# A change to a kernel

A Trainium2 kernel in raw Bass. Each change is traced through the code before it is run; then its result is given, and at the end why.

## The inputs

From the reference program:

~~~python
kernel_name = 'mk_flamingo_gated_d1_seqx_r8_330a80'
~~~

The reference program's inputs, by name, type and shape:

~~~text
x: float32 [8, 128, 128]
ctx_1024: float32 [8, 128, 128]
g_xattn: float32 [1]
g_ffn: float32 [1]
L0_xattn_Wq: float32 [128, 128]
L0_xattn_Wk: float32 [128, 128]
L0_xattn_Wv: float32 [128, 128]
L0_xattn_Wo: float32 [128, 128]
L0_ffn_ln_gamma: float32 [128]
L0_ffn_ln_beta: float32 [128]
L0_ffn_router_w: float32 [8, 128]
L0_ffn_gate_up_w: float32 [8, 768, 128]
L0_ffn_down_w: float32 [8, 128, 384]
L0_ffn_shared_gate_up_w: float32 [256, 128]
L0_ffn_shared_down_w: float32 [128, 128]
~~~

## The kernel

This version passes the check below. Parts that the changes do not touch are left out, as marked.

~~~python
import concourse.bass as bass
from concourse import mybir
from contextlib import ExitStack
B, T, D = 8, 128, 128
H, HD = 16, 8
SETS, ROWS = 4, 4
COPIES = 3
E, F = 8, 384
FC = F // T
SF = 128
PAIRS = 2 * B * T
TILES = PAIRS // T + E - 1
TT = TILES + 1
HALF = B * T // 2
UNITS = SETS * B
EPS = 1e-5
GU, DN = 2 * F, FC * D
CREDIT = 16
SKIP = 4096.0
WQ, WK, WV, WO, WSG, WSU, WSD, WR = 0, 128, 256, 384, 512, 640, 768, 896
WSMALL = WR + E
C_ID, C_LT, C_CM, C_SL, C_TL = 0, 128, 256, 384, 512
C_LQ, C_LK, C_EW, C_J, C_PK, C_TK, C_ON = 536, 537, 538, 546, 554, 570, 586
CONST = 588
def gated_layer(nc, x_h, ctxT_h, vec_h, wsmall_h, wgu_h, wdn_h, const_h, out_h):
    f32, f32r, bf16, i32 = mybir.dt.float32, mybir.dt.float32r, mybir.dt.bfloat16, mybir.dt.int32
    ALU, ACT, AX = mybir.AluOpType, mybir.ActivationFunctionType, mybir.AxisListType.X
    ctx = ExitStack()
    with ctx:
        def sb(name, shape, dt=f32):
            return ctx.enter_context(nc.sbuf_tensor(name, shape, dt))
        def sem(name):
            return ctx.enter_context(nc.semaphore(name))
        norm_d = nc.dram_tensor("norm_d", (B * T, D), f32, kind="Internal").ap()
        y_d = nc.dram_tensor("y_d", (PAIRS, D), f32, kind="Internal").ap()
        X = sb("X", [T, B * D])
        cT = sb("cT", [D, 2, T])
        vec = sb("vec", [T, 2 * D + 2])
        wsm = sb("wsm", [D, WSMALL])
        wstk = sb("wstk", [D, 2, SETS, 4 * 32])
        cst = sb("cst", [T, CONST])
        identb = sb("identb", [T, T], bf16)
        ltb = sb("ltb", [T, T], bf16)
        maskb = sb("maskb", [T, SETS, T], bf16)
        onesb = sb("onesb", [T, T], bf16)
        onesr = sb("onesr", [T, T], f32r)
        slotb = sb("slotb", [T, T], bf16)
        tg = sb("tg", [T, 2])
        st1 = sb("st1", [T, B, 6])
# ... lines 50 to 53 left out
        xn = sb("xn", [T, 2, D])
        xT = sb("xT", [D, T])
        tq = sb("tq", [T, SETS, T], f32r)
        tk = sb("tk", [T, SETS, T], f32r)
        qS = sb("qS", [T, 2, SETS, T], f32r)
        kS = sb("kS", [T, 2, SETS, ROWS, T], f32r)
        V = sb("V", [T, 2, H, HD + 1])
        nm = sb("nm", [T, 4, SETS])
        R = sb("R", [T, 2, SETS, T], f32r)
        P = sb("P", [T, 4, SETS, T])
        rec = sb("rec", [T, H])
        att = sb("att", [T, D])
        aT = sb("aT", [D, T])
        X2 = sb("X2", [T, B * D])
        x2 = sb("x2", [T, 2, D])
        st2 = sb("st2", [T, 2, 6])
        mv2 = sb("mv2", [T, 2, 2])
        ve2 = sb("ve2", [T, 2])
        r2 = sb("r2", [T, 2])
        ng = sb("ng", [T, D])
        nr = sb("nr", [T, 2, D])
        NT = sb("NT", [D, B * T])
        wst = sb("wst", [D, 2, GU])
        WH = sb("WH", [D, E * GU], f32r)
        WL = sb("WL", [D, E * GU], f32r)
        WD = sb("WD", [D, E * DN])
# ... lines 80 to 85 left out
        M = sb("M", [T, 2, B, E])
# ... lines 87 to 92 left out
        base = sb("base", [T, E])
# ... lines 94 to 117 left out
        XG = sb("XG", [T, 4, D])
# ... lines 119 to 123 left out
        Y = sb("Y", [T, 2, D])
        YG = sb("YG", [T, B, 2, D])
        out_sb = sb("out_sb", [T, B, D])
        bank = [ctx.enter_context(nc.psum_tensor(f"bank{n}", [128, 512], f32)) for n in range(8)]
        Sb, Tb, Ob, Qb, Kb, Mi = bank[0:2], bank[2:4], bank[4], bank[5], bank[6], bank[7]
        def sems(name, n):
            return [sem(f"{name}{m}") for m in range(n)]
        ld_small, ld_const, ld_vec, ld_d = (sem("ld_" + n) for n in ("small", "const", "vec", "d"))
        ld_x, ld_c, ld_w, st_n, ld_y = (sems(n, 2) for n in ("ld_x", "ld_c", "ld_w", "st_n", "ld_y"))
        pe_S, pe_T, pe_PV, v_max, p_R, p_mask, a_exp = (
            sems(n, SETS) for n in ("pe_S", "pe_T", "pe_PV", "v_max", "p_R", "p_mask", "a_exp"))
        pe_xT, pe_q, pe_k, pe_v, pe_aT, pe_wo, pe_nT = (sem("pe_" + n) for n in ("xT", "q", "k", "v", "aT", "wo", "nT"))
        v_xn, v_q, v_k, v_rec, v_att, v_x2, v_st2, v_mv2, v_ve2, v_ng, v_n, v_wl = (
            sem("v_" + n) for n in ("xn", "q", "k", "rec", "att", "x2", "st2", "mv2", "ve2", "ng", "n", "wl"))
        a_xT, a_tq, a_tk, a_v, a_aT, a_nT, a_x2, a_wh = (
            sem("a_" + n) for n in ("xT", "tq", "tk", "v", "aT", "nT", "x2", "wh"))
        p_r2 = sem("p_r2")
        v_setup, v_st1, v_ve1, p_set, p_r1, a_tg = (sem(n) for n in ("v_setup", "v_st1", "v_ve1", "p_set", "p_r1", "a_tg"))
        pe_lg, pe_rank, pe_tab, v_rt, a_ex, a_e2, v_ready = (
            sem(n) for n in ("pe_lg", "pe_rank", "pe_tab", "v_rt", "a_ex", "a_e2", "v_ready"))
        pe_sgu, pe_sy, a_ss, v_sh, v_x3 = (sem(n) for n in ("pe_sgu", "pe_sy", "a_ss", "v_sh", "v_x3"))
# ... lines 145 to 147 left out
        p_go, v_go = sem("p_go"), sem("v_go")
        v_f1, v_out, st_o = sem("v_f1"), sem("v_out"), sem("st_o")
        block = ctx.enter_context(nc.Block())
        def done(eng, list_, n, m, by=1):
            q, m = divmod(m, 4)
            if not isinstance(n, int) or n + q >= 0:
                eng.wait_ge(list_[m], (n + (q + 1)) * by)
        def unit_done(eng, list_, i, w):
            q, m = divmod(w, SETS)
            if not isinstance(i, int) or i + q >= 0:
                eng.wait_ge(list_[m], i + (q + 1))
        def seq_done(eng, s, i, c):
            if not isinstance(i, int) or i + c >= 0:
                eng.wait_ge(s, i + (c + 1))
        def load_done(eng, list_, i, c):
            q, m = divmod(c, 2)
            eng.wait_ge(list_[m], i * 8 + 16 * (q + 1))
        def has(i, c):
            return not isinstance(i, int) or 0 <= i + c < B
        def seq(b):
            return bass.ds(b * T, T)
        def over_pairs(eng, body):
            body(0)
            with eng.Fori(2, B - 3, 2) as i:
                body(i)
            body(B - 2)
        def over_tiles(eng, step):
            last = (TILES - 3) // 4
            for m in range(4):
                step(0, m)
            with eng.Fori(1, last) as n:
                for m in range(4):
                    step(n, m)
            for k in range(4 * last, TILES + 2):
                step(k // 4, k % 4)
        def tile_in(n, m):
            return not isinstance(n, int) or 0 <= 4 * n + m < TILES
        @block.sync
        def _(sp):
            def load_x(h):
                bs = slice(h * B // 2, (h + 1) * B // 2)
                sp.dma_start(X[:, :].rearrange("p (b d) -> p b d", b=B)[:, bs, :],
                             x_h.rearrange("(b p) d -> p b d", b=B)[:, bs, :]).then_inc(ld_x[h], 16)
            def load_c(b, c):
                sp.dma_start(cT[:, c, :], ctxT_h[:, seq(b)]).then_inc(ld_c[c], 16)
            def load_w(e, c):
                sp.dma_start(wst[:, c, :], wgu_h[bass.ds(e * D, D), :]).then_inc(ld_w[c], 16)
# ... lines 195 to 197 left out
            load_x(1)
            sp.dma_start(wsm[:, :], wsmall_h).then_inc(ld_small, 16)
            sp.dma_start(cst[:, :], const_h).then_inc(ld_const, 16)
            load_c(0, 0)
            load_c(1, 1)
            sp.dma_start(vec[:, :], vec_h.to_broadcast((T, 2 * D + 2))).then_inc(ld_vec, 16)
            load_w(0, 0)
            load_w(1, 1)
            sp.dma_start(WD[:, :], wdn_h).then_inc(ld_d, 16)
            def pair(i):
                for c in range(2):
                    b = i + c
                    if has(i, c + 2):
                        seq_done(sp, pe_v, i, c)
                        load_c(b + 2, c)
                    if has(i, c - 2):
                        seq_done(sp, v_n, i, c - 2)
                        sp.dma_start(norm_d[seq(b - 2), :], nr[:, c, :]).then_inc(st_n[c], 16)
                    if has(i, c + 2):
                        seq_done(sp, a_wh, i, c)
                        seq_done(sp, v_wl, i, c)
                        load_w(b + 2, c)
            over_pairs(sp, pair)
            for c in range(2):
                seq_done(sp, v_n, B - 2, c)
                sp.dma_start(norm_d[seq(B - 2 + c), :], nr[:, c, :]).then_inc(st_n[c], 16)
            for m in range(4):
                sp.wait_ge(sca[m], 16 * len(range(m, TILES, 4)))
            yv = y_d.rearrange("(b p k) d -> p b (k d)", b=B, k=2)
            for h in range(2):
                bs = slice(h * B // 2, (h + 1) * B // 2)
                sp.dma_start(YG[:, bs, :, :].rearrange("p b k d -> p b (k d)"), yv[:, bs, :]).then_inc(ld_y[h], 16)
            for h in range(2):
                bs = slice(h * B // 2, (h + 1) * B // 2)
                sp.wait_ge(v_out, (h + 1) * B // 2)
                sp.dma_start(out_h.rearrange("(b p) d -> p b d", b=B)[:, bs, :], out_sb[:, bs, :]).then_inc(st_o, 16)
            sp.wait_ge(st_o, 32)
        @block.gpsimd
        def _(pool):
            pool.memset(mhalf[:, :], -0.5).then_inc(p_set, 1)
            for c in range(2):
                pool.memset(kS[:, c].bitcast(f32), 0.0).then_inc(p_set, 1)
            pool.memset(V[:, :, :, HD:HD + 1], 1.0).then_inc(p_set, 1)
            pool.memset(Mb[:, B, :], 0.0).then_inc(p_set, 1)
            pool.wait_ge(p_set, 1)
            pool.wait_ge(v_ve1, 1)
            pool.tensor_tensor(r1[:, :], ve1[:, :], mhalf[:, :], ALU.pow).then_inc(p_r1, 1)
            def diag(i, w):
                unit_done(pool, v_max, i, w)
                unit_done(pool, pe_T, i, w - 2)
                pool.sem_inc(p_go, 1)
                pool.affine_select(out=R[:, w % 2], in_=nm[:, w % 4, :].unsqueeze(2).to_broadcast((T, ROWS, T)),
                                   pattern=[[0, ROWS], [-1, T]], compare_op=ALU.is_equal, fill=0.0, base=0,
                                   channel_multiplier=1).then_inc(p_R[w % 4], 1)
            def causal(i, w):
                unit_done(pool, a_exp, i, w)
                pool.sem_inc(p_go, 1)
                pool.affine_select(out=P[:, w % 4], in_=P[:, w % 4], pattern=[[0, ROWS], [1, T]],
                                   compare_op=ALU.is_ge, fill=0.0, base=0, channel_multiplier=-1).then_inc(p_mask[w % 4], 1)
            def rstd2(i, c):
                seq_done(pool, v_ve2, i, c)
                pool.tensor_tensor(r2[:, c % 2:c % 2 + 1], ve2[:, c % 2:c % 2 + 1], mhalf[:, 0:1], ALU.pow).then_inc(p_r2, 1)
            diag(0, 0)
            def pair(i):
                for w in range(8):
                    c, s = divmod(w, SETS)
                    if has(i, (w + 1) // SETS):
                        diag(i, w + 1)
                    if not isinstance(i, int) or 4 * i + w >= 1:
                        causal(i, w - 1)
                    if s == 0 and has(i, c - 2):
                        rstd2(i, c - 2)
            over_pairs(pool, pair)
            causal(B - 2, 7)
            rstd2(B - 2, 0)
            rstd2(B - 2, 1)
            pool.wait_ge(v_ready, 1)
            for c in range(2):
                pool.wait_ge(st_n[c], CREDIT + 16 * B // 2)
            def gather(n, m):
                done(pool, v_gi, n, m)
                done(pool, pe_gT, n, m - 4)
                pool.sem_inc(p_go, 1)
                pool.indirect_dma_start(XG[:, m % 4, :], None, norm_d, bass.IndirectOffsetOnAxis(gring[:, m % 4:m % 4 + 1], 0),
                                        bounds_check=B * T - 1, oob_is_err=False).then_inc(gat[m % 4], 16)
            def scatter(n, m):
                done(pool, v_si, n, m)
                done(pool, a_y, n, m)
                pool.sem_inc(p_go, 1)
                pool.indirect_dma_start(y_d, bass.IndirectOffsetOnAxis(sring[:, m % 2:m % 2 + 1], 0), Y[:, m % 2, :], None,
                                        bounds_check=PAIRS - 1, oob_is_err=False).then_inc(sca[m % 4], 16)
            for m in range(3):
                gather(0, m)
            def step(n, m):
                if tile_in(n, m + 3):
                    gather(n, m + 3)
                if tile_in(n, m - 2):
                    scatter(n, m - 2)
            over_tiles(pool, step)
        @block.scalar
        def _(act):
# ... lines 299 to 301 left out
            def x_out(i, c):
                seq_done(act, pe_xT, i, c)
                seq_done(act, pe_q, i, c - 1)
                act.activation(xT[:, :], Mi[:, 0:T], ACT.Copy).then_inc(a_xT, 1)
            def qkv(i, c):
                seq_done(act, pe_q, i, c)
                seq_done(act, v_q, i, c - 1)
                act.activation(tq[:, :, :], Qb[:, :].rearrange("p (s t) -> p s t", s=SETS), ACT.Copy,
                               scale=cst[:, C_LQ:C_LQ + 1]).then_inc(a_tq, 1)
                seq_done(act, pe_k, i, c)
                seq_done(act, v_k, i, c - 1)
                act.activation(tk[:, :, :], Kb[:, :].rearrange("p (s t) -> p s t", s=SETS), ACT.Copy,
                               scale=cst[:, C_LK:C_LK + 1]).then_inc(a_tk, 1)
                seq_done(act, pe_v, i, c)
                unit_done(act, pe_PV, i, SETS * (c - 1) - 1)
                act.activation(V[:, c % 2, :, 0:HD], Mi[:, 0:D].rearrange("p (h e) -> p h e", h=H), ACT.Copy)\
                   .then_inc(a_v, 1)
            def expo(i, w):
                unit_done(act, pe_T, i, w)
                unit_done(act, pe_PV, i, w - 4)
                act.activation(P[:, w % 4], Tb[w % 2][:, :].rearrange("p (j t) -> p j t", j=ROWS), ACT.Exp,
                               scale=HD ** -0.5).then_inc(a_exp[w % 4], 1)
            def att_out(i, c):
                seq_done(act, pe_aT, i, c)
                seq_done(act, pe_wo, i, c - 1)
                act.activation(aT[:, :], Mi[:, 0:T], ACT.Copy).then_inc(a_aT, 1)
            def keep(i, c):
                seq_done(act, v_x2, i, c)
                act.activation(X2[:, seq(i + c)], x2[:, c % 2, :], ACT.Copy).then_inc(a_x2, 1)
            def n_out(i, c):
                seq_done(act, pe_nT, i, c)
                act.activation(NT[:, seq(i + c)], Qb[:, 0:T], ACT.Copy).then_inc(a_nT, 1)
            def w_hi(i, c):
                load_done(act, ld_w, i, c)
                act.activation(WH[:, bass.ds((i + c) * GU, GU)], wst[:, c, :], ACT.Copy).then_inc(a_wh, 1)
            x_out(0, 0)
            qkv(0, 0)
            def pair(i):
                for w in range(8):
                    c, s = divmod(w, SETS)
                    if s == 0 and has(i, c + 1):
                        x_out(i, c + 1)
                    if s == 1 and has(i, c + 1):
                        qkv(i, c + 1)
                    if s == 2 and has(i, c - 2):
                        keep(i, c - 2)
                    if s == 3 and has(i, c - 1):
                        att_out(i, c - 1)
                    if s == 3 and has(i, c - 2):
                        n_out(i, c - 2)
                    expo(i, w)
                    if s == 2:
                        w_hi(i, c)
            over_pairs(act, pair)
            last = B - 2
            att_out(last, 1)
            keep(last, 0)
            n_out(last, 0)
            keep(last, 1)
            n_out(last, 1)
            act.wait_ge(v_rt, 2)
            act.activation(ex[:, :, :], lg[:, :, :], ACT.Exp).then_inc(a_ex, 1)
            act.wait_ge(v_rt, V_DP)
            act.activation(col["e2"][:, :], col["dp"][:, :], ACT.Exp).then_inc(a_e2, 1)
            for h in range(2):
                act.wait_ge(pe_sgu, 2 * h + 1)
                act.activation(sS[:, h * HALF:(h + 1) * HALF], bank[3 + h][:, :], ACT.Silu).then_inc(a_ss, 1)
            def tok_hi(n, m):
                done(act, pe_gT, n, m)
                done(act, pe_gu, n, m - 2)
                act.activation(gTh[:, m % 2, :], bank[4][:, 0:T], ACT.Copy).then_inc(a_gh[m % 4], 1)
            tok_hi(0, 0)
            def step(n, m):
                if tile_in(n, m - 1):
                    done(act, pe_hT, n, m - 1)
                    done(act, pe_y, n, m - 3)
                    act.activation(hT[:, (m - 1) % 2, :], bank[5 + (m - 1) % 2][:, 0:F], ACT.Copy).then_inc(a_hT[(m - 1) % 4], 1)
                if tile_in(n, m + 1):
                    tok_hi(n, m + 1)
                if tile_in(n, m - 2):
                    done(act, pe_y, n, m - 2)
                    done(act, sca, n, m - 4, 16)
                    act.activation(Y[:, m % 2, :], bank[7][:, 0:D], ACT.Copy).then_inc(a_y[(m - 2) % 4], 1)
                if tile_in(n, m):
                    done(act, pe_gu, n, m)
                    done(act, v_h, n, m - 2)
                    act.activation(gS[:, m % 2, :], bank[m % 2][:, 0:F], ACT.Silu).then_inc(a_s[m % 4], 1)
            over_tiles(act, step)
        @block.vector
        def _(dve):
# ... lines 392 to 398 left out
            dve.wait_ge(v_st1, 2 * B)
            dve.tensor_scalar(ve1[:, :], mv1[:, :, 1], EPS, None, ALU.add).then_inc(v_ve1, 1)
            for n in range(2):
                dve.memset(wstk[:, n], 0.0).then_inc(v_setup, 1)
            dve.wait_ge(ld_small, 16)
            dve.wait_ge(v_setup, 2)
            for n, o in ((0, WQ), (1, WK)):
                for r in range(COPIES):
                    d = wstk[:, n].rearrange("p s (j r e) -> p (s j) r e", j=ROWS, e=HD)
                    dve.tensor_copy(d[:, :, r, :], wsm[:, o:o + D].rearrange("p (h e) -> p h e", e=HD)).then_inc(v_setup, 1)
            dve.wait_ge(ld_const, 16)
            for dst, src in ((identb[:, :], C_ID), (ltb[:, :], C_LT), (slotb[:, :], C_SL)):
                dve.tensor_copy(dst, cst[:, src:src + T]).then_inc(v_setup, 1)
            dve.tensor_copy(maskb[:, :, :], cst[:, C_CM:C_CM + T].unsqueeze(1).to_broadcast((T, SETS, T))).then_inc(v_setup, 1)
            dve.tensor_copy(onesr[:, :], cst[:, C_ON:C_ON + 1].to_broadcast((T, T))).then_inc(v_setup, 1)
            dve.tensor_copy(onesb[:, :], cst[:, C_ON:C_ON + 1].to_broadcast((T, T))).then_inc(v_setup, 1)
            def normalise(i, c):
                seq_done(dve, pe_xT, i, c - 2)
                b = i + c
                dve.tensor_scalar(xn[:, c % 2, :], X[:, seq(b)], mv1[:, bass.ds(b, 1), 0], r1[:, bass.ds(b, 1)],
                                  ALU.subtract, ALU.mult).then_inc(v_xn, 1)
            def stack(i, c):
                seq_done(dve, a_tq, i, c)
                unit_done(dve, pe_T, i, SETS * (c - 1) - 1)
                dve.tensor_tensor(qS[:, c % 2], Qb[:, :].rearrange("p (s t) -> p s t", s=SETS), tq[:, :, :].bitcast(f32),
                                  ALU.subtract).then_inc(v_q, 1)
                seq_done(dve, a_tk, i, c)
                for j in range(ROWS):
                    r = slice(32 * j, 32 * j + 32)
                    last = dve.tensor_tensor(kS[r, c % 2, :, j, :], Kb[r, :].rearrange("p (s t) -> p s t", s=SETS),
                                             tk[r, :, :].bitcast(f32), ALU.subtract)
                last.then_inc(v_k, 1)
            def negmax(i, w):
                unit_done(dve, pe_S, i, w)
                unit_done(dve, p_R, i, w - 4)
                dve.tensor_reduce(nm[:, w % 4, :], Sb[w % 2][:, :].rearrange("p (j t) -> p j t", j=ROWS), AX, ALU.max,
                                  negate=True).then_inc(v_max[w % 4], 1)
            def weigh(i, c):
                o = Ob[:, 0:H * (HD + 1)].rearrange("p (h e) -> p h e", h=H)
                unit_done(dve, pe_PV, i, SETS * c + SETS - 1)
                dve.reciprocal(rec[:, :], o[:, :, HD]).then_inc(v_rec, 1)
                seq_done(dve, v_rec, i, c)
                seq_done(dve, pe_aT, i, c - 1)
                dve.tensor_tensor(att[:, :].rearrange("p (h e) -> p h e", h=H), o[:, :, 0:HD],
                                  rec[:, :].unsqueeze(2).to_broadcast((T, H, HD)), ALU.mult).then_inc(v_att, 1)
            def residual(i, c):
                b = i + c
                seq_done(dve, pe_wo, i, c)
                dve.scalar_tensor_tensor(x2[:, c % 2, :], Mi[:, 0:D], tg[:, 0:1], X[:, seq(b)], ALU.mult,
                                         ALU.add).then_inc(v_x2, 1)
                seq_done(dve, v_x2, i, c)
                dve.bn_stats(st2[:, c % 2, :], x2[:, c % 2, :]).then_inc(v_st2, 1)
                seq_done(dve, v_st2, i, c)
                dve.sem_inc(v_go, 1)
                dve.bn_aggr(mv2[:, c % 2, :], st2[:, c % 2, :]).then_inc(v_mv2, 1)
                seq_done(dve, v_mv2, i, c)
                dve.tensor_scalar(ve2[:, c % 2:c % 2 + 1], mv2[:, c % 2, 1:2], 1.0 + EPS, EPS * EPS, ALU.mult,
                                  ALU.add).then_inc(v_ve2, 1)
            def normed(i, c):
                q, m = divmod(c, 2)
                dve.wait_ge(st_n[m], i * 8 + 16 * (q + 1))
                dve.scalar_tensor_tensor(ng[:, :], x2[:, c % 2, :], mv2[:, c % 2, 0:1], vec[:, 0:D], ALU.subtract,
                                         ALU.mult).then_inc(v_ng, 1)
                seq_done(dve, v_ng, i, c)
                seq_done(dve, p_r2, i, c)
                dve.scalar_tensor_tensor(nr[:, c % 2, :], ng[:, :], r2[:, c % 2:c % 2 + 1], vec[:, D:2 * D], ALU.mult,
                                         ALU.add).then_inc(v_n, 1)
            def w_lo(i, c):
                e = bass.ds((i + c) * GU, GU)
                seq_done(dve, a_wh, i, c)
                dve.tensor_tensor(WL[:, e], wst[:, c, :], WH[:, e].bitcast(f32), ALU.subtract).then_inc(v_wl, 1)
            dve.wait_ge(p_r1, 1)
            normalise(0, 0)
            normalise(0, 1)
# ... lines 473 to 476 left out
            def pair(i):
                for w in range(8):
                    c, s = divmod(w, SETS)
                    if has(i, (w + 1) // SETS):
                        negmax(i, w + 1)
                    if s == 0 and has(i, c - 2):
                        residual(i, c - 2)
                    if s == 1 and has(i, c + 1):
                        stack(i, c + 1)
                    if s == 1 and has(i, c - 2):
                        normed(i, c - 2)
                    if s == 2 and has(i, c - 1):
                        weigh(i, c - 1)
                    if s == 2 and has(i, c + 2):
                        normalise(i, c + 2)
                    if s == 3:
                        w_lo(i, c)
            over_pairs(dve, pair)
            last = B - 2
            residual(last, 0)
# ... lines 497 to 501 left out
            def link(ins):
                steps[0] += 1
                ins.then_inc(v_rt, 1)
                dve.wait_ge(v_rt, steps[0])
            def wide(a):
                return a.unsqueeze(2).to_broadcast((T, B, E))
# ... lines 508 to 571 left out
            for h in range(2):
                hs = slice(h * HALF, (h + 1) * HALF)
                dve.wait_ge(a_ss, h + 1)
                dve.wait_ge(pe_sgu, 2 * h + 2)
                dve.tensor_tensor(sH[:, hs], sS[:, hs], bank[5 + h][:, :], ALU.mult).then_inc(v_sh, 1)
            for h in range(2):
                hs = slice(h * HALF, (h + 1) * HALF)
                dve.wait_ge(pe_sy, h + 1)
                dve.scalar_tensor_tensor(X2[:, hs], bank[h][:, :], tg[:, 1:2], X2[:, hs], ALU.mult, ALU.add).then_inc(v_x3, 1)
            def tok_lo(n, m):
                done(dve, a_gh, n, m)
                done(dve, pe_gu, n, m - 2)
                dve.tensor_tensor(gTl[:, m % 2, :], bank[4][:, 0:T], gTh[:, m % 2, :].bitcast(f32),
                                  ALU.subtract).then_inc(v_gl[m % 4], 1)
            def in_indices(n, m):
                done(dve, gat, n, m - 4, 16)
                dve.tensor_copy(gring[:, m % 4:m % 4 + 1], gtok[:, bass.ds(4 * n + m, 1)]).then_inc(v_gi[m % 4], 1)
            def out_indices(n, m):
                done(dve, sca, n, m - 2, 16)
                dve.tensor_copy(sring[:, m % 2:m % 2 + 1], sidx[:, bass.ds(4 * n + m, 1)]).then_inc(v_si[m % 4], 1)
# ... lines 592 to 594 left out
            def step(n, m):
                if tile_in(n, m + 3):
                    in_indices(n, m + 3)
                if tile_in(n, m - 2):
                    out_indices(n, m - 2)
                if tile_in(n, m + 1):
                    tok_lo(n, m + 1)
                if tile_in(n, m):
                    done(dve, a_s, n, m)
                    done(dve, pe_hT, n, m - 2)
                    dve.tensor_tensor(gH[:, m % 2, :], gS[:, m % 2, :], bank[2 + m % 2][:, 0:F], ALU.mult).then_inc(v_h[m % 4], 1)
# ... lines 606 to 621 left out
        def _(pe):
            ident = cst[:, C_ID:C_ID + T]
            def x_T(i, c):
                seq_done(pe, v_xn, i, c)
                seq_done(pe, a_v, i, c - 1)
                seq_done(pe, v_x2, i, c - 3)
                pe.transpose(Mi[:, 0:T], xn[:, c % 2, :], ident).then_inc(pe_xT, 1)
            def qkv(i, c):
                seq_done(pe, a_xT, i, c)
                for s in range(SETS):
                    last = pe.matmul(Qb[:, s * T:(s + 1) * T], wstk[:, 0, s, :], xT[:, :], start=True, stop=True)
                last.then_inc(pe_q, 1)
                load_done(pe, ld_c, i, c)
                seq_done(pe, v_k, i, c - 1)
                for s in range(SETS):
                    last = pe.matmul(Kb[:, s * T:(s + 1) * T], wstk[:, 1, s, :], cT[:, c % 2, :], start=True, stop=True)
                last.then_inc(pe_k, 1)
                pe.matmul(Mi[:, 0:D], cT[:, c % 2, :], wsm[:, WV:WV + D], start=True, stop=True).then_inc(pe_v, 1)
            def scores(i, w):
                c, s = divmod(w, SETS)
                if s == 0:
                    seq_done(pe, v_q, i, c)
                    seq_done(pe, v_k, i, c)
                unit_done(pe, v_max, i, w - 2)
                pe.matmul(Sb[w % 2][:, :], identb[:, :], maskb[:, :, :].rearrange("p s t -> p (s t)"), start=True, stop=False)
                pe.matmul(Sb[w % 2][:, :], qS[:, c % 2, s, :], kS[:, c % 2, s].rearrange("p j t -> p (j t)"), start=False,
                          stop=True).then_inc(pe_S[w % 4], 1)
            def scores_T(i, w):
                c, s = divmod(w, SETS)
                unit_done(pe, a_exp, i, w - 2)
                for j in range(ROWS):
                    pe.matmul(Tb[w % 2][:, j * T:(j + 1) * T], kS[:, c % 2, s, j, :], qS[:, c % 2, s, :], start=(j == 0), stop=False)
                unit_done(pe, p_R, i, w)
                pe.matmul(Tb[w % 2][:, :], onesr[:, :], R[:, w % 2].rearrange("p j t -> p (j t)"), start=False,
                          stop=True).then_inc(pe_T[w % 4], 1)
            def values(i, w):
                c, s = divmod(w, SETS)
                unit_done(pe, p_mask, i, w)
                if s == 0:
                    seq_done(pe, a_v, i, c)
                    seq_done(pe, v_att, i, c - 1)
                for j in range(ROWS):
                    h = ROWS * s + j
                    last = pe.matmul(Ob[:, h * (HD + 1):(h + 1) * (HD + 1)], P[:, w % 4, j, :], V[:, c % 2, h, :],
                                     start=(s == 0 and j == 0), stop=(s == SETS - 1 and j == ROWS - 1))
                last.then_inc(pe_PV[w % 4], 1)
            def att_T(i, c):
                seq_done(pe, v_att, i, c)
                pe.transpose(Mi[:, 0:T], att[:, :], ident).then_inc(pe_aT, 1)
            def out_proj(i, c):
                seq_done(pe, a_aT, i, c)
                pe.matmul(Mi[:, 0:D], aT[:, :], wsm[:, WO:WO + D], start=True, stop=True).then_inc(pe_wo, 1)
            def n_T(i, c):
                seq_done(pe, v_n, i, c)
                pe.transpose(Qb[:, 0:T], nr[:, c % 2, :], ident).then_inc(pe_nT, 1)
            pe.wait_ge(v_setup, 2 + 2 * COPIES + 6)
            x_T(0, 0)
            qkv(0, 0)
            pe.wait_ge(p_set, 4)
            scores(0, 0)
            def pair(i):
                for w in range(8):
                    c, s = divmod(w, SETS)
                    if has(i, (w + 1) // SETS):
                        scores(i, w + 1)
                    if not isinstance(i, int) or 4 * i + w >= 2:
                        values(i, w - 2)
                    if s == 0 and has(i, c + 1):
                        x_T(i, c + 1)
                    if s == 1 and has(i, c + 1):
                        qkv(i, c + 1)
                    if s == 3 and has(i, c - 2):
                        seq_done(pe, v_q, i, c + 1 if has(i, c + 1) else c)
                        n_T(i, c - 2)
                    scores_T(i, w)
                    if s == 2 and has(i, c - 1):
                        seq_done(pe, a_v, i, c + 1 if has(i, c + 1) else c)
                        att_T(i, c - 1)
                    if s == 3 and has(i, c - 1):
                        out_proj(i, c - 1)
            over_pairs(pe, pair)
            last = B - 2
            values(last, 6)
            values(last, 7)
            seq_done(pe, v_x2, last, 0)
            att_T(last, 1)
# ... lines 708 to 711 left out
            for b in range(B):
                pe.wait_ge(a_nT, b + 1)
                mm = pe.matmul(bank[0][:, b * E:(b + 1) * E], NT[:, b * T:(b + 1) * T], wsm[:, WR:WR + E], start=(b == 0),
                               stop=(b == B - 1))
# ... lines 716 to 737 left out
            def tok_T(n, m):
                done(pe, gat, n, m, 16)
                done(pe, v_gl, n, m - 1)
                pe.transpose(bank[4][:, 0:T], XG[:, m % 4, :], ident).then_inc(pe_gT[m % 4], 1)
            pe.wait_ge(v_x3, 2)
            pe.wait_ge(ld_d, 16)
            for c in range(2):
                pe.wait_ge(v_wl, E // 2)
            tok_T(0, 0)
            def step(n, m):
                k = 4 * n + m
                if tile_in(n, m):
                    e = pe.value_load(goff[0:1, bass.ds(k, 1)], min_val=0, max_val=(E - 1) * GU)
                    done(pe, a_gh, n, m)
                    done(pe, v_gl, n, m)
                    done(pe, a_s, n, m - 2)
                    done(pe, v_h, n, m - 2)
                    gh, gl = gTh[:, m % 2, :], gTl[:, m % 2, :]
                    for o, bk in ((0, bank[m % 2]), (F, bank[2 + m % 2])):
                        w = bass.ds(e + o, F)
                        pe.matmul(bk[:, 0:F], gh, WH[:, w], start=True, stop=False)
                        pe.matmul(bk[:, 0:F], gl, WH[:, w], start=False, stop=False)
                        last = pe.matmul(bk[:, 0:F], gh, WL[:, w], start=False, stop=True)
                    last.then_inc(pe_gu[m % 4], 1)
                if tile_in(n, m - 1):
                    done(pe, v_h, n, m - 1)
                    done(pe, a_hT, n, m - 3)
                    for f in range(FC):
                        last = pe.transpose(bank[5 + (m - 1) % 2][:, f * T:(f + 1) * T], gH[:, (m - 1) % 2, f * T:(f + 1) * T], ident)
                    last.then_inc(pe_hT[(m - 1) % 4], 1)
                if tile_in(n, m + 1):
                    tok_T(n, m + 1)
                if tile_in(n, m - 2):
                    e = pe.value_load(doff[0:1, bass.ds(k - 2, 1)], min_val=0, max_val=(E - 1) * DN)
                    done(pe, a_hT, n, m - 2)
                    done(pe, a_y, n, m - 3)
                    for f in range(FC):
                        last = pe.matmul(bank[7][:, 0:D], hT[:, m % 2, f * T:(f + 1) * T], WD[:, bass.ds(e + f * D, D)],
                                         start=(f == 0), stop=(f == FC - 1))
                    last.then_inc(pe_y[(m - 2) % 4], 1)
            over_tiles(pe, step)
V_MB = 5 + 5 + 6 + 1
V_DP = V_MB + 1
V_BV = V_DP + 6 + 3 + 4 + 2 + 2
def kernel(**inputs):
# ... lines 783 to 800 left out
    const[:, C_TK:C_TK + 2 * B] = 2 * T * _np.tile(_np.arange(B), 2)
# ... lines 802 to 817 left out
    for name, v in arrays.items():
        ins["in_" + name] = _np.ascontiguousarray(v)
        args.append(nc.dram_tensor("in_" + name, v.shape, _mybir.dt.from_np(v.dtype), kind="ExternalInput").ap())
    args.append(nc.dram_tensor("out", (B * T, D), _mybir.dt.float32, kind="ExternalOutput").ap())
# ... lines 822 to 825 left out
~~~

## The check

Each version is built for the chip and then run in the instruction-level simulator with its race detector on. The run must end, and the outputs must be finite and agree with the reference within bounds. A version can fail by a data race, a semaphore race, a deadlock, NaN or inf, wrong values, a read of memory that it has not written, or a refusal by the build. The simulator fills memory that was never written with NaN and refuses most reads of bytes that still belong to an earlier tile.

## Change 1, to the kernel above

~~~diff
--- before.py
+++ after.py
@@ -43,7 +43,6 @@
         ltb = sb("ltb", [T, T], bf16)
         maskb = sb("maskb", [T, SETS, T], bf16)
         onesb = sb("onesb", [T, T], bf16)
-        onesr = sb("onesr", [T, T], f32r)
         slotb = sb("slotb", [T, T], bf16)
         tg = sb("tg", [T, 2])
         st1 = sb("st1", [T, B, 6])
@@ -57,10 +56,11 @@
         tk = sb("tk", [T, SETS, T], f32r)
         qS = sb("qS", [T, 2, SETS, T], f32r)
         kS = sb("kS", [T, 2, SETS, ROWS, T], f32r)
+        kC = sb("kC", [T, SETS, T], f32r)
         V = sb("V", [T, 2, H, HD + 1])
         nm = sb("nm", [T, 4, SETS])
-        R = sb("R", [T, 2, SETS, T], f32r)
-        P = sb("P", [T, 4, SETS, T])
+        P = sb("P", [T, 2, ROWS, T])
+        PT = sb("PT", [T, 2, ROWS, T])
         rec = sb("rec", [T, H])
         att = sb("att", [T, D])
         aT = sb("aT", [D, T])
@@ -129,15 +129,14 @@
         def sems(name, n):
             return [sem(f"{name}{m}") for m in range(n)]
         ld_small, ld_const, ld_vec, ld_d = (sem("ld_" + n) for n in ("small", "const", "vec", "d"))
-        ld_x, ld_c, ld_w, st_n, ld_y = (sems(n, 2) for n in ("ld_x", "ld_c", "ld_w", "st_n", "ld_y"))
-        pe_S, pe_T, pe_PV, v_max, p_R, p_mask, a_exp = (
-            sems(n, SETS) for n in ("pe_S", "pe_T", "pe_PV", "v_max", "p_R", "p_mask", "a_exp"))
+        ld_x, ld_c, ld_w, st_k, st_n, ld_y = (sems(n, 2) for n in ("ld_x", "ld_c", "ld_w", "st_k", "st_n", "ld_y"))
+        pe_S, pe_T, pe_PV, v_max, a_exp, a_PT = (sems(n, SETS) for n in ("pe_S", "pe_T", "pe_PV", "v_max", "a_exp", "a_PT"))
         pe_xT, pe_q, pe_k, pe_v, pe_aT, pe_wo, pe_nT = (sem("pe_" + n) for n in ("xT", "q", "k", "v", "aT", "wo", "nT"))
-        v_xn, v_q, v_k, v_rec, v_att, v_x2, v_st2, v_mv2, v_ve2, v_ng, v_n, v_wl = (
-            sem("v_" + n) for n in ("xn", "q", "k", "rec", "att", "x2", "st2", "mv2", "ve2", "ng", "n", "wl"))
-        a_xT, a_tq, a_tk, a_v, a_aT, a_nT, a_x2, a_wh = (
-            sem("a_" + n) for n in ("xT", "tq", "tk", "v", "aT", "nT", "x2", "wh"))
-        p_r2 = sem("p_r2")
+        v_xn, v_q, v_kc, v_k, v_rec, v_att, v_x2, v_st2, v_mv2, v_ve2, v_ng, v_n = (
+            sem("v_" + n) for n in ("xn", "q", "kc", "k", "rec", "att", "x2", "st2", "mv2", "ve2", "ng", "n"))
+        a_xT, a_tq, a_tk, a_v, a_aT, a_nT, a_wh = (
+            sem("a_" + n) for n in ("xT", "tq", "tk", "v", "aT", "nT", "wh"))
+        p_r2, p_x2, p_wl = (sem("p_" + n) for n in ("r2", "x2", "wl"))
         v_setup, v_st1, v_ve1, p_set, p_r1, a_tg = (sem(n) for n in ("v_setup", "v_st1", "v_ve1", "p_set", "p_r1", "a_tg"))
         pe_lg, pe_rank, pe_tab, v_rt, a_ex, a_e2, v_ready = (
             sem(n) for n in ("pe_lg", "pe_rank", "pe_tab", "v_rt", "a_ex", "a_e2", "v_ready"))
@@ -159,9 +158,9 @@
         def seq_done(eng, s, i, c):
             if not isinstance(i, int) or i + c >= 0:
                 eng.wait_ge(s, i + (c + 1))
-        def load_done(eng, list_, i, c):
+        def load_done(eng, list_, i, c, by=1):
             q, m = divmod(c, 2)
-            eng.wait_ge(list_[m], i * 8 + 16 * (q + 1))
+            eng.wait_ge(list_[m], i * (8 * by) + 16 * by * (q + 1))
         def has(i, c):
             return not isinstance(i, int) or 0 <= i + c < B
         def seq(b):
@@ -204,9 +203,18 @@
             load_w(0, 0)
             load_w(1, 1)
             sp.dma_start(WD[:, :], wdn_h).then_inc(ld_d, 16)
+            def stack(i, c):
+                seq_done(sp, v_kc, i, c)
+                unit_done(sp, pe_S, i, SETS * (c - 1) - 1)
+                for j in (2, 3):
+                    r = slice(32 * j, 32 * j + 32)
+                    sp.dma_start(kS[r, c % 2, :, j, :].bitcast(f32), kC[r, :, :].bitcast(f32)).then_inc(st_k[c % 2], 16)
+            stack(0, 0)
             def pair(i):
                 for c in range(2):
                     b = i + c
+                    if has(i, c + 1):
+                        stack(i, c + 1)
                     if has(i, c + 2):
                         seq_done(sp, pe_v, i, c)
                         load_c(b + 2, c)
@@ -215,7 +223,7 @@
                         sp.dma_start(norm_d[seq(b - 2), :], nr[:, c, :]).then_inc(st_n[c], 16)
                     if has(i, c + 2):
                         seq_done(sp, a_wh, i, c)
-                        seq_done(sp, v_wl, i, c)
+                        seq_done(sp, p_wl, i, c)
                         load_w(b + 2, c)
             over_pairs(sp, pair)
             for c in range(2):
@@ -242,35 +250,29 @@
             pool.wait_ge(p_set, 1)
             pool.wait_ge(v_ve1, 1)
             pool.tensor_tensor(r1[:, :], ve1[:, :], mhalf[:, :], ALU.pow).then_inc(p_r1, 1)
-            def diag(i, w):
-                unit_done(pool, v_max, i, w)
-                unit_done(pool, pe_T, i, w - 2)
-                pool.sem_inc(p_go, 1)
-                pool.affine_select(out=R[:, w % 2], in_=nm[:, w % 4, :].unsqueeze(2).to_broadcast((T, ROWS, T)),
-                                   pattern=[[0, ROWS], [-1, T]], compare_op=ALU.is_equal, fill=0.0, base=0,
-                                   channel_multiplier=1).then_inc(p_R[w % 4], 1)
-            def causal(i, w):
-                unit_done(pool, a_exp, i, w)
-                pool.sem_inc(p_go, 1)
-                pool.affine_select(out=P[:, w % 4], in_=P[:, w % 4], pattern=[[0, ROWS], [1, T]],
-                                   compare_op=ALU.is_ge, fill=0.0, base=0, channel_multiplier=-1).then_inc(p_mask[w % 4], 1)
             def rstd2(i, c):
                 seq_done(pool, v_ve2, i, c)
                 pool.tensor_tensor(r2[:, c % 2:c % 2 + 1], ve2[:, c % 2:c % 2 + 1], mhalf[:, 0:1], ALU.pow).then_inc(p_r2, 1)
-            diag(0, 0)
+            def keep(i, c):
+                seq_done(pool, v_x2, i, c)
+                pool.sem_inc(p_go, 1)
+                pool.tensor_copy(X2[:, seq(i + c)], x2[:, c % 2, :]).then_inc(p_x2, 1)
+            def w_lo(i, c):
+                e = bass.ds((i + c) * GU, GU)
+                seq_done(pool, a_wh, i, c)
+                pool.sem_inc(p_go, 1)
+                pool.tensor_tensor(WL[:, e], wst[:, c, :], WH[:, e].bitcast(f32), ALU.subtract).then_inc(p_wl, 1)
             def pair(i):
-                for w in range(8):
-                    c, s = divmod(w, SETS)
-                    if has(i, (w + 1) // SETS):
-                        diag(i, w + 1)
-                    if not isinstance(i, int) or 4 * i + w >= 1:
-                        causal(i, w - 1)
-                    if s == 0 and has(i, c - 2):
+                for c in range(2):
+                    if has(i, c - 2):
                         rstd2(i, c - 2)
+                    if has(i, c - 2):
+                        keep(i, c - 2)
+                    w_lo(i, c)
             over_pairs(pool, pair)
-            causal(B - 2, 7)
-            rstd2(B - 2, 0)
-            rstd2(B - 2, 1)
+            for c in range(2):
+                rstd2(B - 2, c)
+                keep(B - 2, c)
             pool.wait_ge(v_ready, 1)
             for c in range(2):
                 pool.wait_ge(st_n[c], CREDIT + 16 * B // 2)
@@ -309,7 +311,7 @@
                 act.activation(tq[:, :, :], Qb[:, :].rearrange("p (s t) -> p s t", s=SETS), ACT.Copy,
                                scale=cst[:, C_LQ:C_LQ + 1]).then_inc(a_tq, 1)
                 seq_done(act, pe_k, i, c)
-                seq_done(act, v_k, i, c - 1)
+                seq_done(act, v_kc, i, c - 1)
                 act.activation(tk[:, :, :], Kb[:, :].rearrange("p (s t) -> p s t", s=SETS), ACT.Copy,
                                scale=cst[:, C_LK:C_LK + 1]).then_inc(a_tk, 1)
                 seq_done(act, pe_v, i, c)
@@ -317,17 +319,21 @@
                 act.activation(V[:, c % 2, :, 0:HD], Mi[:, 0:D].rearrange("p (h e) -> p h e", h=H), ACT.Copy)\
                    .then_inc(a_v, 1)
             def expo(i, w):
+                unit_done(act, v_max, i, w)
+                unit_done(act, pe_T, i, w - 2)
+                for j in range(ROWS):
+                    last = act.activation(P[:, w % 2, j, :], Sb[w % 2][:, j * T:(j + 1) * T], ACT.Exp,
+                                          bias=nm[:, w % 4, j:j + 1])
+                last.then_inc(a_exp[w % 4], 1)
+            def p_out(i, w):
                 unit_done(act, pe_T, i, w)
-                unit_done(act, pe_PV, i, w - 4)
-                act.activation(P[:, w % 4], Tb[w % 2][:, :].rearrange("p (j t) -> p j t", j=ROWS), ACT.Exp,
-                               scale=HD ** -0.5).then_inc(a_exp[w % 4], 1)
+                unit_done(act, pe_PV, i, w - 2)
+                act.activation(PT[:, w % 2], Tb[w % 2][:, :].rearrange("p (j t) -> p j t", j=ROWS), ACT.Copy)\
+                   .then_inc(a_PT[w % 4], 1)
             def att_out(i, c):
                 seq_done(act, pe_aT, i, c)
                 seq_done(act, pe_wo, i, c - 1)
                 act.activation(aT[:, :], Mi[:, 0:T], ACT.Copy).then_inc(a_aT, 1)
-            def keep(i, c):
-                seq_done(act, v_x2, i, c)
-                act.activation(X2[:, seq(i + c)], x2[:, c % 2, :], ACT.Copy).then_inc(a_x2, 1)
             def n_out(i, c):
                 seq_done(act, pe_nT, i, c)
                 act.activation(NT[:, seq(i + c)], Qb[:, 0:T], ACT.Copy).then_inc(a_nT, 1)
@@ -339,25 +345,24 @@
             def pair(i):
                 for w in range(8):
                     c, s = divmod(w, SETS)
+                    expo(i, w)
                     if s == 0 and has(i, c + 1):
                         x_out(i, c + 1)
+                    if not isinstance(i, int) or 4 * i + w >= 1:
+                        p_out(i, w - 1)
                     if s == 1 and has(i, c + 1):
                         qkv(i, c + 1)
-                    if s == 2 and has(i, c - 2):
-                        keep(i, c - 2)
+                    if s == 2:
+                        w_hi(i, c)
                     if s == 3 and has(i, c - 1):
                         att_out(i, c - 1)
                     if s == 3 and has(i, c - 2):
                         n_out(i, c - 2)
-                    expo(i, w)
-                    if s == 2:
-                        w_hi(i, c)
             over_pairs(act, pair)
             last = B - 2
+            p_out(last, 7)
             att_out(last, 1)
-            keep(last, 0)
             n_out(last, 0)
-            keep(last, 1)
             n_out(last, 1)
             act.wait_ge(v_rt, 2)
             act.activation(ex[:, :, :], lg[:, :, :], ACT.Exp).then_inc(a_ex, 1)
@@ -405,12 +410,12 @@
             for n, o in ((0, WQ), (1, WK)):
                 for r in range(COPIES):
                     d = wstk[:, n].rearrange("p s (j r e) -> p (s j) r e", j=ROWS, e=HD)
-                    dve.tensor_copy(d[:, :, r, :], wsm[:, o:o + D].rearrange("p (h e) -> p h e", e=HD)).then_inc(v_setup, 1)
+                    dve.tensor_scalar(d[:, :, r, :], wsm[:, o:o + D].rearrange("p (h e) -> p h e", e=HD),
+                                      HD ** -0.5 if n == 0 else 1.0, None, ALU.mult).then_inc(v_setup, 1)
             dve.wait_ge(ld_const, 16)
             for dst, src in ((identb[:, :], C_ID), (ltb[:, :], C_LT), (slotb[:, :], C_SL)):
                 dve.tensor_copy(dst, cst[:, src:src + T]).then_inc(v_setup, 1)
             dve.tensor_copy(maskb[:, :, :], cst[:, C_CM:C_CM + T].unsqueeze(1).to_broadcast((T, SETS, T))).then_inc(v_setup, 1)
-            dve.tensor_copy(onesr[:, :], cst[:, C_ON:C_ON + 1].to_broadcast((T, T))).then_inc(v_setup, 1)
             dve.tensor_copy(onesb[:, :], cst[:, C_ON:C_ON + 1].to_broadcast((T, T))).then_inc(v_setup, 1)
             def normalise(i, c):
                 seq_done(dve, pe_xT, i, c - 2)
@@ -419,18 +424,22 @@
                                   ALU.subtract, ALU.mult).then_inc(v_xn, 1)
             def stack(i, c):
                 seq_done(dve, a_tq, i, c)
-                unit_done(dve, pe_T, i, SETS * (c - 1) - 1)
+                unit_done(dve, pe_S, i, SETS * (c - 1) - 1)
                 dve.tensor_tensor(qS[:, c % 2], Qb[:, :].rearrange("p (s t) -> p s t", s=SETS), tq[:, :, :].bitcast(f32),
                                   ALU.subtract).then_inc(v_q, 1)
                 seq_done(dve, a_tk, i, c)
-                for j in range(ROWS):
+                if has(i, c - 1):
+                    load_done(dve, st_k, i, c - 1, 2)
+                dve.tensor_tensor(kC[:, :, :], Kb[:, :].rearrange("p (s t) -> p s t", s=SETS), tk[:, :, :].bitcast(f32),
+                                  ALU.subtract).then_inc(v_kc, 1)
+                seq_done(dve, v_kc, i, c)
+                for j in (0, 1):
                     r = slice(32 * j, 32 * j + 32)
-                    last = dve.tensor_tensor(kS[r, c % 2, :, j, :], Kb[r, :].rearrange("p (s t) -> p s t", s=SETS),
-                                             tk[r, :, :].bitcast(f32), ALU.subtract)
+                    last = dve.tensor_copy(kS[r, c % 2, :, j, :], kC[r, :, :])
                 last.then_inc(v_k, 1)
             def negmax(i, w):
                 unit_done(dve, pe_S, i, w)
-                unit_done(dve, p_R, i, w - 4)
+                unit_done(dve, a_exp, i, w - 4)
                 dve.tensor_reduce(nm[:, w % 4, :], Sb[w % 2][:, :].rearrange("p (j t) -> p j t", j=ROWS), AX, ALU.max,
                                   negate=True).then_inc(v_max[w % 4], 1)
             def weigh(i, c):
@@ -463,10 +472,6 @@
                 seq_done(dve, p_r2, i, c)
                 dve.scalar_tensor_tensor(nr[:, c % 2, :], ng[:, :], r2[:, c % 2:c % 2 + 1], vec[:, D:2 * D], ALU.mult,
                                          ALU.add).then_inc(v_n, 1)
-            def w_lo(i, c):
-                e = bass.ds((i + c) * GU, GU)
-                seq_done(dve, a_wh, i, c)
-                dve.tensor_tensor(WL[:, e], wst[:, c, :], WH[:, e].bitcast(f32), ALU.subtract).then_inc(v_wl, 1)
             dve.wait_ge(p_r1, 1)
             normalise(0, 0)
             normalise(0, 1)
@@ -489,8 +494,6 @@
                         weigh(i, c - 1)
                     if s == 2 and has(i, c + 2):
                         normalise(i, c + 2)
-                    if s == 3:
-                        w_lo(i, c)
             over_pairs(dve, pair)
             last = B - 2
             residual(last, 0)
@@ -574,6 +577,7 @@
                 dve.wait_ge(a_ss, h + 1)
                 dve.wait_ge(pe_sgu, 2 * h + 2)
                 dve.tensor_tensor(sH[:, hs], sS[:, hs], bank[5 + h][:, :], ALU.mult).then_inc(v_sh, 1)
+            dve.wait_ge(p_x2, B)
             for h in range(2):
                 hs = slice(h * HALF, (h + 1) * HALF)
                 dve.wait_ge(pe_sy, h + 1)
@@ -632,7 +636,7 @@
                     last = pe.matmul(Qb[:, s * T:(s + 1) * T], wstk[:, 0, s, :], xT[:, :], start=True, stop=True)
                 last.then_inc(pe_q, 1)
                 load_done(pe, ld_c, i, c)
-                seq_done(pe, v_k, i, c - 1)
+                seq_done(pe, v_kc, i, c - 1)
                 for s in range(SETS):
                     last = pe.matmul(Kb[:, s * T:(s + 1) * T], wstk[:, 1, s, :], cT[:, c % 2, :], start=True, stop=True)
                 last.then_inc(pe_k, 1)
@@ -642,27 +646,26 @@
                 if s == 0:
                     seq_done(pe, v_q, i, c)
                     seq_done(pe, v_k, i, c)
-                unit_done(pe, v_max, i, w - 2)
+                    load_done(pe, st_k, i, c, 2)
+                unit_done(pe, a_exp, i, w - 2)
                 pe.matmul(Sb[w % 2][:, :], identb[:, :], maskb[:, :, :].rearrange("p s t -> p (s t)"), start=True, stop=False)
                 pe.matmul(Sb[w % 2][:, :], qS[:, c % 2, s, :], kS[:, c % 2, s].rearrange("p j t -> p (j t)"), start=False,
                           stop=True).then_inc(pe_S[w % 4], 1)
-            def scores_T(i, w):
-                c, s = divmod(w, SETS)
-                unit_done(pe, a_exp, i, w - 2)
+            def weights_T(i, w):
+                unit_done(pe, a_exp, i, w)
+                unit_done(pe, a_PT, i, w - 2)
                 for j in range(ROWS):
-                    pe.matmul(Tb[w % 2][:, j * T:(j + 1) * T], kS[:, c % 2, s, j, :], qS[:, c % 2, s, :], start=(j == 0), stop=False)
-                unit_done(pe, p_R, i, w)
-                pe.matmul(Tb[w % 2][:, :], onesr[:, :], R[:, w % 2].rearrange("p j t -> p (j t)"), start=False,
-                          stop=True).then_inc(pe_T[w % 4], 1)
+                    last = pe.transpose(Tb[w % 2][:, j * T:(j + 1) * T], P[:, w % 2, j, :], ident)
+                last.then_inc(pe_T[w % 4], 1)
             def values(i, w):
                 c, s = divmod(w, SETS)
-                unit_done(pe, p_mask, i, w)
+                unit_done(pe, a_PT, i, w)
                 if s == 0:
                     seq_done(pe, a_v, i, c)
                     seq_done(pe, v_att, i, c - 1)
                 for j in range(ROWS):
                     h = ROWS * s + j
-                    last = pe.matmul(Ob[:, h * (HD + 1):(h + 1) * (HD + 1)], P[:, w % 4, j, :], V[:, c % 2, h, :],
+                    last = pe.matmul(Ob[:, h * (HD + 1):(h + 1) * (HD + 1)], PT[:, w % 2, j, :], V[:, c % 2, h, :],
                                      start=(s == 0 and j == 0), stop=(s == SETS - 1 and j == ROWS - 1))
                 last.then_inc(pe_PV[w % 4], 1)
             def att_T(i, c):
@@ -674,7 +677,7 @@
             def n_T(i, c):
                 seq_done(pe, v_n, i, c)
                 pe.transpose(Qb[:, 0:T], nr[:, c % 2, :], ident).then_inc(pe_nT, 1)
-            pe.wait_ge(v_setup, 2 + 2 * COPIES + 6)
+            pe.wait_ge(v_setup, 2 + 2 * COPIES + 5)
             x_T(0, 0)
             qkv(0, 0)
             pe.wait_ge(p_set, 4)
@@ -682,25 +685,27 @@
             def pair(i):
                 for w in range(8):
                     c, s = divmod(w, SETS)
+                    if not isinstance(i, int) or 4 * i + w >= 1:
+                        weights_T(i, w - 1)
                     if has(i, (w + 1) // SETS):
                         scores(i, w + 1)
+                    if s == 0 and has(i, c + 1):
+                        x_T(i, c + 1)
                     if not isinstance(i, int) or 4 * i + w >= 2:
                         values(i, w - 2)
-                    if s == 0 and has(i, c + 1):
-                        x_T(i, c + 1)
                     if s == 1 and has(i, c + 1):
                         qkv(i, c + 1)
-                    if s == 3 and has(i, c - 2):
-                        seq_done(pe, v_q, i, c + 1 if has(i, c + 1) else c)
-                        n_T(i, c - 2)
-                    scores_T(i, w)
                     if s == 2 and has(i, c - 1):
                         seq_done(pe, a_v, i, c + 1 if has(i, c + 1) else c)
                         att_T(i, c - 1)
                     if s == 3 and has(i, c - 1):
                         out_proj(i, c - 1)
+                    if s == 3 and has(i, c - 2):
+                        seq_done(pe, v_q, i, c + 1 if has(i, c + 1) else c)
+                        n_T(i, c - 2)
             over_pairs(pe, pair)
             last = B - 2
+            weights_T(last, 7)
             values(last, 6)
             values(last, 7)
             seq_done(pe, v_x2, last, 0)
@@ -741,8 +746,7 @@
                 pe.transpose(bank[4][:, 0:T], XG[:, m % 4, :], ident).then_inc(pe_gT[m % 4], 1)
             pe.wait_ge(v_x3, 2)
             pe.wait_ge(ld_d, 16)
-            for c in range(2):
-                pe.wait_ge(v_wl, E // 2)
+            pe.wait_ge(p_wl, E)
             tok_T(0, 0)
             def step(n, m):
                 k = 4 * n + m
~~~

### Trace

1. Hunks in order.
   - `onesr` and `R` go. `kC` [T,4,128] f32r and `PT` [T,2,4,128] appear, and `P` shrinks from 4 slots to 2.
   - Semaphores: `p_R`, `p_mask`, `a_x2`, `v_wl` go; `st_k`, `a_PT`, `v_kc`, `p_x2`, `p_wl` come. `load_done` gains `by`.
   - sync: `stack` sends rows 64-127 of `kC` to `kS`, and `load_w` waits on `p_wl`.
   - gpsimd: `diag` and `causal` go; `keep` and `w_lo` move in.
   - scalar: `expo` reads `Sb` with bias `nm`; `p_out` copies `Tb` to `PT`.
   - vector: the Q half of `wstk` is scaled by HD**-0.5; `stack` goes through `kC`; `negmax` waits on `a_exp`; `p_x2` is awaited.
   - tensor: `weights_T` replaces `scores_T`, `values` reads `PT`, and the order within a trip changes.

2. Space and setup count. Bytes per partition: −512 (`onesr`) −4096 (`R`) −8192 +4096 +4096 (`P`, `PT`) +2048 (`kC`) = −2560. `v_setup` now gets 2 memsets + 6 scaled copies + 3 + 1 + 1 = 13, and the wait `2 + 2 * COPIES + 5` is 13.

3. `st_k` values. Each stack makes two DMAs of 16, so 32 per batch on list b%2. The wait is `i*16 + 32*(q+1)`: batch 0 gives 32; batch 2 (i=2, c=0) gives 64; i=2, c=2 gives 96, the third use of list 0. Could batch b+2 fill a count that belongs to b? Its DMA waits for `v_kc` of b+2, which follows full waits on `st_k` for b and b+1. It also waits for `pe_S` of b's last unit, issued after PE's own wait on `st_k`. Only full totals are awaited.

4. `kC` reuse. Batch b+1 overwrites `kC` after `load_done(dve, st_k, i, c - 1, 2)`, so both DMA reads have landed; the two copies of rows 0-63 are covered by `v_k`, which PE awaits before `scores`, whose `pe_S` the vector engine awaits in `negmax` before the next `stack`. The read after write on that engine has `seq_done(dve, v_kc, i, c)`, the semaphore that the Trainium skill's VectorE page requires. `kS` zeros: the vector engine waits on `p_r1`, behind the memsets on the pool queue, and sync's write follows `v_kc`. Every row block is complete for `scores` through `v_k` and `st_k`.

5. `Kb`, `tk`, `qS`. `Kb` is read by the `tk` activation and then by the `kC` subtract; the next K matmul waits on `v_kc`, and so does the next `tk` write. `qS` and `kS` are now read by `scores` alone, so `pe_S` of unit 4(b−1)−1 (last of b−2) protects them. For b=2 that is `pe_S[3]` ≥ 1.

6. Score ring. `scores(w)` writes `Sb[w%2]` after `a_exp(w-2)`; `negmax(w)` reads after `pe_S`; `expo(w)` reads after `v_max(w)`. Vector and scalar never read that bank together, and PE returns only after the last of four activations. `nm[w%4]` is rewritten after `a_exp(w-4)`. `P[w%2]` is rewritten after `pe_T(w-2)`.

7. Transposed ring. `weights_T(w)` waits on `a_exp(w)` and `a_PT(w-2)`. `p_out(w)` waits on `pe_T(w)` and `pe_PV(w-2)`. `values(w)` waits on `a_PT(w)`. All four transposes fill `Tb[w%2]` columns 0-511 with fp32, one bank.

8. Values. `Sb` holds mask[q,k] plus scaled q·k, and `nm` is minus its row maximum, so `bias=nm` gives exp(s − max). `tq` and the subtract split whatever `Qb` holds, so scaling the Q half of `wstk` scales the sum of the two split parts. The transpose gives `PT[k,j,q]`, the layout that the removed path gave `P`. `causal` is gone, so zeros now come from the mask. Its filling line is left out; the old row maximum used it, yet its magnitude is not printed.

9. Does the loop lock? At w=4b+1, PE runs `weights_T(4b)`, `scores(4b+2)`, `values(4b-1)`, `qkv(b+1)`. ACT runs `expo(4b+1)`, `p_out(4b)`, `qkv(b+1)`. `expo(4b+1)` needs `negmax(4b+1)`, issued one vector trip earlier; `p_out(4b)` needs PE's first item; `values(4b-1)` needs `p_out(4b-1)` from ACT's previous trip. At s=2, `values(4b)` waits for `v_att(b-1)`, and `weigh(b-1)` needs `pe_PV(4b-1)`, already issued. At s=3, `out_proj` needs `att_out`, which needs `att_T` of s=2. Sync's `stack(b+1)` needs `v_kc`, older `pe_S` and the waits ahead of it on sync (`pe_v`, `v_n`, `a_wh`, `p_wl`), all of older batches. No cycle appears.

10. Tail. The last trip of PE's last pair issues `weights_T(6)` and `values(5)`, then `out_proj` and `n_T`; after the pair come `weights_T(7)`, `values(6)`, `values(7)`. ACT issues `p_out(6)` in the last trip and `p_out(7)` after it. Waits resolve in that order.

11. `Mi` and `Qb` under the new order. `x_T(b+1)` still waits on `a_v(b)` and `v_x2(b-2)`. `n_T(b-2)` writes `Qb` after `v_q(b+1)`. The next Q matmul waits on `a_xT(b+2)`, which follows `n_out(b-2)` on ACT's FIFO.

12. `x2` after `keep` moved to the pool. `residual(b)` overwrites the slot that `keep(b-2)` reads, with no wait on `p_x2`. Pool order is `keep(b-2)`, `w_lo(b)`, `rstd2(b-1)`; the vector engine runs `normed(b-1)`, with its `p_r2` wait, before `residual(b)`. Each Q7 core finishes its share in order, so `p_r2` of b−1 implies that `keep(b-2)` is done. For b=6, `normed(5)` in the last pair serves. For b=7 the cover is `normed(6)` ahead of `residual(7)`, in vector lines 497 to 501, which are left out. This stays open.

13. `X2`, `WL`, `wst`. `dve.wait_ge(p_x2, B)` precedes the final `X2` update; PE waits on `p_wl` ≥ 8; sync reloads `wst` after `a_wh` and `p_wl`. All operands of the pool's new instructions are in SBUF, so the ban on PSUM is respected.

14. Operand legality. `kC` is read as f32r into f32r by `tensor_copy`, equal dtypes. The DMA bitcasts both sides to f32, so it makes no cast on a sync-issued queue, and its bytes were rounded when `kC` was written. Both DMA sides are [32,4,128] at partitions 64 and 96.

15. No printed line leads to a failure. The riskiest new access is pool `keep` reading `x2`, closed in the loop by `seq_done(dve, p_r2, i, c)` in `normed`; for the last batch it rests on an order that is left out. A pass is forecast, with a data race on `x2` as the main alternative.

Verdict before the run: it passes the check (chance of passing: 77 in 100).

### Result

The version passed the check.

## Why change 1 passed

A near version failed with a data race:

~~~text
RaceCondition: Single-core race (core 0)
READ(X2) without proper synchronization with prior op WRITE(X2) which is Pool instruction #35, but this READ is only synchronized with Pool instructions through #34.
Prior Instruction I-274 :  PL TensorCopy out=[dt.float32@X2_set+896:[[1024, 128], [1, 128]]] in=[dt.float32@x2_set+128:[[256, 128], [1, 128]]]  update:S[p_x2]++1
[cut]
~~~

From that version to this one:

~~~diff
--- before.py
+++ after.py
@@ -578,4 +578,5 @@
                 dve.wait_ge(pe_sgu, 2 * h + 2)
                 dve.tensor_tensor(sH[:, hs], sS[:, hs], bank[5 + h][:, :], ALU.mult).then_inc(v_sh, 1)
+            dve.wait_ge(p_x2, B)
             for h in range(2):
                 hs = slice(h * HALF, (h + 1) * HALF)
~~~

The easiest place to break is `X2` for the last batch. `keep` now runs on the Pool, and `keep(B - 2, 1)` writes `X2[:, seq(7)]`, columns 896 to 1023. The vector engine later reads `X2[:, hs]` in the update that increments `v_x3`; for h = 1 that is columns 512 to 1023.

In the earlier passing kernel `keep(last, 1)` sat on the scalar queue ahead of the `Silu` activations that raise `a_ss`, and the vector engine waits on `a_ss` before this update. With `keep` on the Pool, that order no longer covers the write.

`dve.wait_ge(p_x2, B)` restores it: eight `keep` copies each add 1 to `p_x2`, so 8 means all have completed.

The near version lacks only this line. Its message names the Pool `TensorCopy` into `X2_set+896` from `x2_set+128`, with `p_x2` as its update: `keep` of batch 7. The cut part hides the reader; it is likely the h = 1 update. "through #34" fits the `p_r2` wait in `normed`, which covers `rstd2` of batch 7 but not the `keep` behind it; that link is likely, not printed.

The deciding rule fits the message: a read on another engine is ordered after a write only once its engine's waits cover that very write.

The trace in hindsight. The forecast was right. Step 13 decided it: "`dve.wait_ge(p_x2, B)` precedes the final `X2` update", the one line whose removal is shown to fail. Step 15 ranked the `x2` read of step 12 as riskiest instead; the near run blames `X2`.



Step 12 left the overwrite of `x2` by batch 7 open, on left-out lines. The pass settles it for the checker: a sufficient order exists, though whether `normed(6)` gives it is not printed. Step 8 rested on the unprinted mask fill; the matching output settles that it suffices for these inputs. On the chip, not run.

To carry over. When a copy moves to another engine, list every later reader of its destination that was ordered by the old engine's queue, and check that a wait which covers every instance of the copy that it reads, such as one on the copy's own semaphore, stands before each.
